# A change to a kernel

A Trainium2 kernel in Tile for eight cores. Each change is traced through the code before it is run; then its result is given, and at the end why.

## The inputs

From the reference program:

~~~python
kernel_name = 'mk_conv_preact_d2_conv_nhwc256_836ebb'
~~~

The reference program's inputs, by name, type and shape, before any split over the cores:

~~~text
x: bfloat16 [1, 128, 256, 256]
L0_conv_nonbatched_bias: bfloat16 [1, 8, 256, 256]
L0_conv_Wq: bfloat16 [256, 256]
L0_conv_Wk: bfloat16 [256, 256]
L0_conv_Wv: bfloat16 [256, 256]
L0_conv_Wg: bfloat16 [256, 256]
L0_conv_gating_bias: bfloat16 [256]
L0_conv_Wo: bfloat16 [256, 256]
L0_conv_bo: bfloat16 [256]
L1_conv_mask: bfloat16 [1, 128, 256]
L1_conv_nonbatched_bias: bfloat16 [1, 8, 256, 256]
L1_conv_w_qkv: bfloat16 [768, 256]
L1_conv_w_gate: bfloat16 [256, 256]
L1_conv_gating_bias: bfloat16 [256]
L1_conv_w_o: bfloat16 [256, 256]
L1_conv_b_o: bfloat16 [256]
~~~

## The kernel

This version passes the check below.

~~~python
import numpy as np
import concourse.libnrt as ln
from concourse import mybir
from concourse.kernels.custom_comms.operand import get_peer_info
BF = mybir.dt.bfloat16
F32 = mybir.dt.float32
AF = mybir.ActivationFunctionType
OP = mybir.AluOpType
AX = mybir.AxisListType
GROUPS = [list(range(8))]
SCALE = 32.0 ** -0.5
NROW = 16
NPAIR = 8
NU = 4 * NPAIR
REC_MAX = 2.0**8
REC_MIN = 2.0**-60
BIAS_SQ_MAX = 1600.0
LOGICAL = {a.logical: a for a in (ln.ArmIdentity(k, n=128) for k in range(128))}
def input_shard_spec():
    return {
        "x": (None, ("core_a", "core_b", "hbm"), None, None),
        "L1_conv_mask": (None, ("core_a", "core_b", "hbm"), None),
    }
def col(ap_1d, tile_, nc, eng):
    eng.dma_start(out=tile_, in_=ap_1d.rearrange("(k p) -> p k", p=128))
def kernel(tc, ins, outs):
    nc = tc.nc
    x = ins["x"]
    out = outs[0]
    const = tc.sbuf_pool(name="const", bufs=1)
    cp = const.__enter__()
    work_cm = tc.sbuf_pool(name="work", bufs=2)
    wk = work_cm.__enter__()
    ident = cp.tile([128, 128], BF, name="ident")
    grp = cp.tile([128, 128], F32, name="grp")
    ones_bf = cp.tile([128, 1], BF, name="ones_bf")
    nc.scalar.dma_start(out=ident[:], in_=nc.inline_tensor(np.eye(128, dtype=mybir.dt.np(BF)), name="c_ident")[:, :])
    g = np.kron(np.eye(16), np.ones((8, 8))).astype(np.float32) / (8.0 * 128 * 256)
    nc.scalar.dma_start(out=grp[:], in_=nc.inline_tensor(g, name="c_grp")[:, :])
    nc.vector.memset(ones_bf[:], 1.0)
    ones_r = cp.tile([1, 128], BF, name="ones_r")
    nc.gpsimd.memset(ones_r[:], 1.0)
    ones_f = cp.tile([128, 128], F32, name="ones_f")
    nc.gpsimd.memset(ones_f[:], 1.0)
    x1T = cp.tile([128, 2, NROW * 256], BF, name="x1T")
    expB1 = cp.tile([128, 8, 2, 256], BF, name="expB1")
    W1 = cp.tile([128, 5, 2, 256], BF, name="W1")
    em = cp.tile([128, 2, NROW], F32, name="em")
    bo_b = cp.tile([128, 256], BF, name="bo_b")
    vecs = cp.tile([128, 3, 2], BF, name="vecs")
    gbh = cp.tile([128, 2, 2], F32, name="gbh")
    rec0 = cp.tile([128, NROW * 2, 2, 4], F32, name="rec0")
    rec1 = cp.tile([128, NROW * 2, 2, 4], F32, name="rec1")
    st1 = cp.tile([128, 2, 2, NPAIR + 1], F32, name="st1")
    bmax = cp.tile([128, 4], F32, name="bmax")
    nrm = cp.tile([128, 2, 4], F32, name="nrm")
    l0_cm = tc.sbuf_pool(name="l0", bufs=1)
    lp = l0_cm.__enter__()
    xT = lp.tile([128, 2, NROW * 256], BF, name="xT")
    expB0 = lp.tile([128, 8, 2, 256], BF, name="expB0")
    W0 = lp.tile([128, 5, 2, 256], BF, name="W0")
    st_cm = tc.sbuf_pool(name="st", bufs=1)
    sp = st_cm.__enter__()
    x_nat = sp.tile([128, NROW, 2, 256], BF, name="x_nat")
    wn = sp.tile([128, 2, 5, 2, 256], BF, name="wn")
    bn = sp.tile([128, 2, 8, 2, 256], BF, name="bn")
    mk = sp.tile([NROW, 256], BF, name="mk")
    mke = sp.tile([NROW, 256], BF, name="mke")
    sst = sp.tile([128, 4], F32, name="sst")
    scr = sp.tile([128, 128], F32, name="scr")
    for a, b in ((0, 4), (4, 8), (8, 12), (12, 15), (15, 16)):
        nc.sync.dma_start(out=x_nat[:, a:b], in_=x[0, a:b].rearrange("r (p t) c -> p r t c", t=2))
    wsrc = [
        [ins["L0_conv_Wq"][:, :], ins["L0_conv_Wk"][:, :], ins["L0_conv_Wv"][:, :], ins["L0_conv_Wg"][:, :], ins["L0_conv_Wo"][:, :]],
        [
            ins["L1_conv_w_qkv"][0:256, :],
            ins["L1_conv_w_qkv"][256:512, :],
            ins["L1_conv_w_qkv"][512:768, :],
            ins["L1_conv_w_gate"][:, :],
            ins["L1_conv_w_o"][:, :],
        ],
    ]
    bsrc = [ins["L0_conv_nonbatched_bias"], ins["L1_conv_nonbatched_bias"]]
    def load_w(l, js=range(5)):
        return [nc.sync.dma_start(out=wn[:, l, j], in_=wsrc[l][j].rearrange("(b p) c -> p b c", p=128)) for j in js]
    def load_b(l, hs=((0, 4), (4, 8))):
        return [
            nc.sync.dma_start(out=bn[:, l, a:b], in_=bsrc[l][0, a:b].rearrange("h (p t) k -> p h t k", t=2)) for a, b in hs
        ]
    load_w(0, (0, 1))
    load_b(0, ((0, 4), (4, 6)))
    bo0 = cp.tile([128, 2], F32, name="bo0")
    psS_cm = tc.psum_pool(name="psS", bufs=2)
    psS = psS_cm.__enter__()
    psP_cm = tc.psum_pool(name="psP", bufs=3)
    psP = psP_cm.__enter__()
    psV_cm = tc.psum_pool(name="psV", bufs=1)
    psV = psV_cm.__enter__()
    ms_cm = tc.manual_schedule(engines={mybir.EngineType.PE, mybir.EngineType.Activation, mybir.EngineType.DVE})
    ms_cm.__enter__()
    zero = sp.tile([128, 512], BF, name="zero")
    nc.vector.memset(zero[:], 0.0)
    def warm_pe(n=1):
        warm = psV.tile([128, 512], F32, name="pv")
        for w in range(n):
            nc.tensor.matmul(warm[:], zero[:, 0:128], zero[:], start=True, stop=True)
    warm_pe(8)
    gram2 = psS.tile([128, 2, 2, 256], F32, name="S")
    sums2 = psS.tile([128, 2, 2, 256], F32, name="S")
    gram = [gram2[:, b].rearrange("p a b -> p (a b)") for b in range(2)]
    sums = [sums2[:, b].rearrange("p a b -> p (a b)") for b in range(2)]
    def ppt():
        return psP.tile([128, 512], F32, name="pp")
    def evac(eng, dst, src, scale=None):
        if eng == 0:
            nc.vector.tensor_copy(dst, src) if scale is None else nc.vector.tensor_scalar(dst, src, scale, None, OP.mult)
        else:
            nc.scalar.activation(dst, src, AF.Copy, scale=1.0 if scale is None else scale)
    def x_transposes(p, eng, bank=None):
        tv = (ppt()[:] if bank is None else bank).bitcast(BF).rearrange("p (b c) -> p b c", b=2)
        for b in range(2):
            for i in range(4):
                nc.tensor.transpose(tv[:, b, i * 128 : i * 128 + 128], x_nat[:, 2 * p + i // 2, i % 2, b * 128 : b * 128 + 128], ident[:])
        fin = lambda: evac(eng, xT[:, :, p * 512 : p * 512 + 512], tv)
        return fin() if bank is None else fin
    def prep_w(l, W, j, eng):
        n = min(2, 5 - j)
        tv = ppt()[:].bitcast(BF).rearrange("p (j k e) -> p j k e", j=2, k=2)
        for jj in range(n):
            for k in range(2):
                for b in range(2):
                    nc.tensor.transpose(tv[:, jj, k, b * 128 : b * 128 + 128], wn[:, l, j + jj, b, k * 128 : k * 128 + 128], ident[:])
        evac(eng, W[:, j : j + n], tv[:, 0:n], scale=0.5 if j == 4 else None)
    def prep_b(l, E, h, bank=None):
        tv = (ppt()[:] if bank is None else bank).bitcast(BF).rearrange("p (h k q) -> p h k q", h=2, k=2)
        for hh in range(2):
            for kt in range(2):
                for qt in range(2):
                    nc.tensor.transpose(tv[:, hh, kt, qt * 128 : qt * 128 + 128], bn[:, l, h + hh, qt, kt::2], ident[:])
        fin = lambda: nc.scalar.activation(E[:, h : h + 2], tv, AF.Exp)
        return fin() if bank is None else fin
    bsq = {}
    marks = {}
    def bias_sq(l, hb, after):
        b2 = sp.tile([128, 1024], BF, name=f"b2_{l}{hb}")
        v = bn[:, l, 2 * hb : 2 * hb + 2].rearrange("p h t k -> p (h t k)")
        sq = nc.gpsimd.tensor_tensor(b2[:], v, v, OP.mult)
        if after is not None:
            tc.add_manual_dep(
                sq.ins, after.ins.name, mybir.DependencyInfo(mybir.DependencyClass.Sync, mybir.DependencyReason.DATA), reason="fill the gap"
            )
        bsq[(l, hb)] = b2
    def bias_sq_end(part):
        pt = ppt()
        for hb in range(4 - 2 * part):
            for c in range(8):
                nc.tensor.matmul(
                    pt[:, hb * 8 + c : hb * 8 + c + 1], bsq[(part, hb)][:, c * 128 : c * 128 + 128], ones_bf[:], start=True, stop=True
                )
        return lambda: nc.vector.tensor_reduce(bmax[:, part : part + 1], pt[:, 0 : 32 - 16 * part], AX.X, OP.max)
    def bias_sq_act(l, hb):
        junk = sp.tile([128, 1024], BF, name="b2_act")
        v = bn[:, l, 2 * hb : 2 * hb + 2].rearrange("p h t k -> p (h t k)")
        nc.scalar.activation(junk[:], v, AF.Square, scale=40.0 / 70.0, accum_out=bmax[:, hb : hb + 1])
    for t in range(2 * NROW):
        for b in range(2):
            blk = x_nat[:, t // 2, t % 2, b * 128 : b * 128 + 128]
            nc.tensor.matmul(gram[b][:, 0:128], blk, blk, start=(t == 0), stop=(t == 31))
            nc.tensor.matmul(sums[b][:, 0:1], blk, ones_bf[:], start=(t == 0), stop=(t == 31))
    for b in range(2):
        nc.vector.tensor_copy(sst[:, b : b + 1], sums[b][:, 0:1])
        pay_last = nc.vector.scalar_tensor_tensor(scr[:], gram[b][:, 0:128], 1.0, ident[:], OP.mult, OP.mult, accum_out=sst[:, 2 + b : 3 + b])
    late = load_w(0, (2, 3)) + load_b(0, ((6, 8),)) + load_w(0, (4,))
    with nc.allow_non_contiguous_dma("small vectors"):
        for i, nm in enumerate(("L0_conv_gating_bias", "L0_conv_bo", "L1_conv_gating_bias")):
            late.append(nc.sync.dma_start(out=vecs[:, i], in_=ins[nm][:].rearrange("(k p) -> p k", p=128)))
    late.append(nc.sync.dma_start(out=bo_b[:], in_=ins["L1_conv_b_o"][:].unsqueeze(0).to_broadcast([128, 256])))
    late.append(nc.sync.dma_start(out=mk[:], in_=ins["L1_conv_mask"][0]))
    late += load_w(1) + load_b(1)
    for d in late:
        tc.add_manual_dep(
            d.ins, pay_last.ins.name, mybir.DependencyInfo(mybir.DependencyClass.Sync, mybir.DependencyReason.DATA), reason="load order"
        )
    def gather(l, payload):
        allst = cp.tile([128, 8, 4], F32, name=f"allst{l}")
        with tc.collective(replica_groups=GROUPS, shared_outs=[allst[:]], sems=1) as cc:
            cc.remote_dma_broadcast_einops(allst[:], payload, remote_sem=cc.sems[0], repeat="R p f -> S p R f")
            cc.wait_inc(cc.sems[0], 16, acquire=[allst[:]])
        return allst
    def stats(l, allst):
        tot = wk.tile([128, 4], F32, name="tot")
        nc.vector.tensor_reduce(tot[:], allst[:].rearrange("p r f -> p f r"), AX.X, OP.add)
        pt = ppt()
        nc.tensor.matmul(pt[:, 0:4], grp[:], tot[:], start=True, stop=True)
        mv = cp.tile([128, 2], F32, name=f"mv{l}")
        nc.vector.tensor_copy(mv[:], pt[:, 0:2])
        mvs[l] = mv
        var = wk.tile([128, 2], F32, name="var")
        nc.vector.scalar_tensor_tensor(var[:], mv[:], -1.0, mv[:], OP.mult, OP.mult)
        nc.vector.scalar_tensor_tensor(var[:], pt[:, 2:4], 1e-5, var[:], OP.add, OP.add)
        marks["pow"] = nc.gpsimd.tensor_tensor(nrm[:, l, 0:2], var[:], half[:], OP.pow)
    mvs = {}
    half = cp.tile([128, 2], F32, name="half")
    nc.gpsimd.memset(half[:], -0.5)
    allst0 = gather(0, sst[:])
    prep_w(0, W0, 0, 1)
    x_transposes(0, 0)
    spare = [psS.tile([128, 2, 2, 256], F32, name="S")[:].rearrange("p a b c -> p a (b c)") for _ in range(2)]
    evs = [prep_b(0, expB0, 0, spare[0][:, 0]), prep_b(0, expB0, 2, spare[0][:, 1])]
    for f in evs:
        f()
    stats(0, allst0)
    for hb in range(2):
        bias_sq(0, hb, marks["pow"])
    x_transposes(1, 0)
    evs = [prep_b(0, expB0, 4, spare[1][:, 0]), x_transposes(2, 1, spare[1][:, 1])]
    for f in evs:
        f()
    def vec_prep():
        nc.vector.tensor_scalar(gbh[:, 0], vecs[:, 0], 0.5, None, OP.mult)
        nc.vector.tensor_scalar(gbh[:, 1], vecs[:, 2], 0.5, None, OP.mult)
        nc.vector.tensor_copy(bo0[:], vecs[:, 1])
    def mask_exp():
        m1 = sp.tile([NROW, 256], F32, name="m1")
        nc.vector.tensor_scalar(m1[:], mk[:], -1.0, 1e9, OP.add, OP.mult)
        nc.scalar.activation(mke[:], m1[:], AF.Exp)
    def mask_prep():
        t = ppt()[:].bitcast(BF)
        for kt in range(2):
            nc.tensor.transpose(t[:, kt * 16 : kt * 16 + 16], mke[:, kt::2], ident[0:16, 0:16])
        return lambda: nc.vector.tensor_copy(em[:].rearrange("p k r -> p (k r)"), t[:, 0:32])
    def make_layer(l, src, W, E, rec, finish_pair, extra, tail):
        st = {}
        def get(p):
            return st.setdefault(p, {})
        def xn(p):
            d = get(p)
            d["xn"] = wk.tile([128, 2, 512], BF, name="xn")
            if p == 0:
                for c in (slice(0, 512),):
                    for k in range(2):
                        nc.vector.tensor_scalar(
                            d["xn"][:, k, c], src[:, k, c], mvs[l][:, k : k + 1], nrm[:, l, k : k + 1], OP.subtract, OP.mult
                        )
                nc.vector.scalar_tensor_tensor(nrm[:, l, 2:4], mvs[l][:], -1.0, nrm[:, l, 0:2], OP.mult, OP.mult)
                return
            for k in range(2):
                eng = nc.vector if l == 1 and k == 1 else nc.gpsimd
                marks["xn"] = eng.tensor_scalar(
                    d["xn"][:, k], src[:, k, 512 * p : 512 * p + 512], nrm[:, l, k : k + 1], nrm[:, l, 2 + k : 3 + k], OP.mult, OP.add
                )
        def proj_T(p, j, name, b, c0=0, n=512, eng=0):
            d = get(p)
            if name not in d:
                d[name] = wk.tile([128, 2, 512], BF, name=name)
            t = ppt()
            for k in range(2):
                nc.tensor.matmul(
                    t[:, 0:n], W[:, j, k, b * 128 : b * 128 + 128], d["xn"][:, k, c0 : c0 + n], start=(k == 0), stop=(k == 1)
                )
            dst = d[name][:, b, c0 : c0 + n]
            if j == 3:
                nc.scalar.activation(dst, t[:, 0:n], AF.Tanh, bias=gbh[:, l, b : b + 1], scale=0.5)
            else:
                evac(eng, dst, t[:, 0:n])
        def proj_V(p, half):
            d = get(p)
            if half == 0:
                d["v"] = wk.tile([128, 4, 8, 33], BF, name="v")
                if l == 0:
                    nc.gpsimd.memset(d["v"][:, :, :, 32:33], 1.0)
                else:
                    for r in range(2):
                        nc.vector.tensor_copy(
                            d["v"][:, 2 * r : 2 * r + 2, :, 32], em[:, :, 2 * p + r].unsqueeze(2).to_broadcast([128, 2, 8])
                        )
            t = ppt()
            for tt in range(2):
                for k in range(2):
                    c0 = half * 256 + tt * 128
                    nc.tensor.matmul(t[:, tt * 256 : tt * 256 + 256], d["xn"][:, k, c0 : c0 + 128], W[:, 2, k], start=(k == 0), stop=(k == 1))
            if l == 0:
                evac(
                    1 if half == 0 and p else 0,
                    d["v"][:, 2 * half : 2 * half + 2, :, 0:32],
                    t[:].rearrange("p (t h c) -> p t h c", t=2, h=8),
                )
            else:
                for tt in range(2):
                    dst = d["v"][:, 2 * half + tt, :, 0:32]
                    tv = t[:, tt * 256 : tt * 256 + 256].rearrange("p (h c) -> p h c", h=8)
                    e = em[:, tt, 2 * p + half : 2 * p + half + 1]
                    if half == 0 and p:
                        nc.scalar.activation(dst, tv, AF.Copy, scale=e)
                    else:
                        nc.vector.tensor_scalar(dst, tv, e, None, OP.mult)
        def qk(s):
            p, i = divmod(s, 4)
            row, hg = divmod(i, 2)
            d = get(p)
            S = [psS.tile([128, 2, 2, 256], F32, name="S") for _ in range(2)]
            for kt in range(2):
                for h4 in range(4):
                    a = 32 * h4
                    nc.tensor.matmul(
                        S[h4 // 2][:, h4 % 2, kt],
                        d["k"][a : a + 32, hg, row * 256 + kt * 128 : row * 256 + kt * 128 + 128],
                        d["q"][a : a + 32, hg, row * 256 : row * 256 + 256],
                        start=True,
                        stop=True,
                        tile_position=(a, 0),
                    )
            for half in range(2):
                P = wk.tile([128, 2, 2, 256], BF, name="P", bufs=4)
                nc.scalar.activation(P[:], S[half][:], AF.Exp, scale=SCALE)
                d[("P", i, half)] = P
        def mult(s, half):
            p, i = divmod(s, 4)
            hg = i % 2
            d = get(p)
            P = d.pop(("P", i, half))
            PB = wk.tile([128, 2, 2, 256], BF, name="PB", bufs=7)
            h0 = hg * 4 + half * 2
            eng = nc.gpsimd if half == 0 and 1 <= s else nc.vector
            marks["mult"] = eng.tensor_tensor(
                PB[:].rearrange("p a b c -> p (a b c)"),
                P[:].rearrange("p a b c -> p (a b c)"),
                E[:, h0 : h0 + 2].rearrange("p a b c -> p (a b c)"),
                OP.mult,
            )
            if eng is nc.gpsimd:
                marks["pool_mult"] = marks["mult"]
            d[("PB", i, half)] = PB
        def pv(s):
            p, i = divmod(s, 4)
            row, hg = divmod(i, 2)
            d = get(p)
            d["pv"] = psV.tile([128, 512], F32, name="pv")[:, 0:264].rearrange("p (t h c) -> p t h c", t=2, h=4)
            for h4 in range(4):
                PB = d[("PB", i, h4 // 2)]
                for qt in range(2):
                    for kt in range(2):
                        nc.tensor.matmul(
                            d["pv"][:, qt, h4],
                            PB[:, h4 % 2, kt, qt * 128 : qt * 128 + 128],
                            d["v"][:, 2 * row + kt, hg * 4 + h4],
                            start=(kt == 0),
                            stop=(kt == 1),
                        )
            rc = rec[:, (2 * p + row) * 2 + hg]
            nc.vector.reciprocal(rc, d["pv"][:, :, :, 32])
            if hg == 0:
                d["w"] = wk.tile([128, 2, 256], BF, name="w")
            nc.vector.tensor_tensor(
                d["w"][:, :, hg * 128 : hg * 128 + 128].rearrange("p t (h c) -> p t h c", h=4),
                d["pv"][:, :, :, 0:32],
                rc.unsqueeze(3).to_broadcast([128, 2, 4, 32]),
                OP.mult,
            )
            if hg == 1:
                d[("w", row)] = d["w"]
        def g1(p):
            d = get(p)
            d["g1"] = wk.tile([128, 2, 512], BF, name="g1")
            nc.vector.tensor_scalar(d["g1"][:], d["g"][:], 1.0, None, OP.add)
        def gate(p, row):
            d = get(p)
            w = d.pop(("w", row))
            wT = ppt()[:].bitcast(BF)[:, 0:512].rearrange("p (b q) -> p b q", b=2)
            for b in range(2):
                for qt in range(2):
                    nc.tensor.transpose(wT[:, b, qt * 128 : qt * 128 + 128], w[:, qt, b * 128 : b * 128 + 128], ident[:])
            if row == 0:
                d["gT"] = wk.tile([128, 2, 512], BF, name="gT")
            nc.vector.tensor_tensor(
                d["gT"][:, :, row * 256 : row * 256 + 256], wT, d["g1"][:, :, row * 256 : row * 256 + 256], OP.mult
            )
        fill = {}
        def build():
            def at(s, f):
                fill.setdefault(s, []).append(f)
            for p in range(NPAIR):
                b = 4 * p
                last = p == NPAIR - 1
                at(b - 3 if p else -1, lambda p=p: xn(p))
                if p == 0:
                    for n, name in enumerate(("q", "k")):
                        for blk, c0, when in ((0, 0, -1), (1, 0, 0), (0, 256, 1), (1, 256, 2)):
                            eng = l if n == 1 and when < 0 else 0
                            at(when, lambda n=n, name=name, blk=blk, c0=c0, eng=eng: proj_T(0, n, name, blk, c0, 256, eng))
                else:
                    at(b - 2, lambda p=p: proj_T(p, 0, "q", 0))
                    at(b - 2, lambda p=p: proj_T(p, 1, "k", 0, eng=1 if p == 1 else l))
                    at(b - 1, lambda p=p: proj_T(p, 0, "q", 1))
                    at(b - 1, lambda p=p: proj_T(p, 1, "k", 1, eng=int(p == 1 and l == 0)))
                at(b if p else 1, lambda p=p: proj_V(p, 0))
                at(b + 1, lambda p=p: proj_V(p, 1))
                at(b + 1, lambda p=p: proj_T(p, 3, "g", 0))
                at(b + (2 if last else 3), lambda p=p: proj_T(p, 3, "g", 1))
                if not (last and l == 1):
                    at(b + (3 if last else 4), lambda p=p: g1(p))
            for p in range(NPAIR):
                b = 4 * p
                last = p == NPAIR - 1
                fin = finish_pair(p, get)
                if not last:
                    at(b + 4, lambda p=p: gate(p, 0))
                    at(b + 6, lambda p=p: gate(p, 1))
                for k, f in fin:
                    at(k, f)
            for k, f in extra:
                at(k, f)
        def run(lo=-9, hi=999):
            if not fill:
                build()
            for s in range(max(lo, min(fill)), min(hi, NU - 1)):
                if s >= 0:
                    qk(s)
                if s >= 1:
                    mult(s - 1, 1)
                for f in fill.get(s, []):
                    f()
                if s >= 0:
                    mult(s, 0)
                if s >= 2:
                    pv(s - 2)
            if hi < NU:
                return
            assert max(fill) <= NU + 2
            tail(qk, mult, pv, gate, g1, get, fill)
        return run
    def fin0(p, get):
        def piece(b, c0, n, idx):
            d = get(p)
            t = ppt()
            for k in range(2):
                nc.tensor.matmul(
                    t[:, 0:n], W0[:, 4, k, b * 128 : b * 128 + 128], d["gT"][:, k, c0 : c0 + n], start=(k == 0), stop=(k == 1)
                )
            dst = slice(512 * p + c0, 512 * p + c0 + n)
            nc.vector.scalar_tensor_tensor(
                x1T[:, b, dst], t[:, 0:n], bo0[:, b : b + 1], xT[:, b, dst], OP.add, OP.add, accum_out=st1[:, 0, b, idx : idx + 1]
            )
        def square(b, c0, n, idx, eng=1):
            sq = lp.tile([128, 512], BF, name=f"sq{eng}")
            src = x1T[:, b, 512 * p + c0 : 512 * p + c0 + n]
            acc = st1[:, 1, b, idx : idx + 1]
            if eng:
                nc.scalar.activation(sq[:, 0:n], src, AF.Square, accum_out=acc)
            else:
                nc.vector.scalar_tensor_tensor(sq[:, 0:n], src, 1.0, src, OP.mult, OP.mult, accum_out=acc)
        b0 = 4 * p
        if p < NPAIR - 1:
            late = p == NPAIR - 2
            return [
                (b0 + (7 if late else 8), lambda: piece(0, 0, 512, p)),
                (b0 + (8 if late else 9), lambda: piece(1, 0, 512, p)),
                (b0 + (8 if late else 10), lambda: square(0, 0, 512, p)),
                (b0 + (9 if late else 12), lambda: square(1, 0, 512, p)),
            ]
        res = []
        for row in range(2):
            for b in range(2):
                res.append((NU + 1 + row, lambda b=b, row=row: piece(b, 256 * row, 256, p + row)))
            for b in range(2):
                res.append((NU + 1 + row, lambda b=b, row=row: square(b, 256 * row, 256, p + row, eng=0 if row and b else 1)))
        return res
    extra0 = [
        (0, lambda: prep_w(0, W0, 2, 0)),
        (0, lambda: prep_b(0, expB0, 6)),
        (0, vec_prep),
        (2, lambda: prep_w(0, W0, 4, 1)),
    ]
    extra0 += [(k, lambda i=i: x_transposes(3 + i, 0)) for i, k in enumerate((5, 9, 13, 17, 21))]
    def tail0(qk, mult, pv, gate, g1, get, fill):
        last = NU - 1
        def go(k):
            for f in fill.get(k, []):
                f()
        qk(last)
        mult(last - 1, 1)
        pv(last - 2)
        go(last)
        mult(last, 0)
        pv(last - 1)
        prep_w(1, W1, 0, 1)
        fill_s = psS.tile([128, 2, 2, 256], F32, name="S")[:, 0].rearrange("p a b -> p (a b)")
        def keep(n):
            for _ in range(n):
                nc.tensor.matmul(fill_s, W0[:, 4, 0, 0:128], W0[:, 0:2, 0], start=True, stop=True)
        keep(3)
        mult(last, 1)
        gate(NPAIR - 1, 0)
        go(last + 1)
        pv(last)
        go(last + 2)
        keep(3)
        gate(NPAIR - 1, 1)
        go(last + 3)
    make_layer(0, xT, W0, expB0, rec0, fin0, extra0, tail0)()
    for l, hb in ((0, 2), (0, 3)):
        bias_sq(l, hb, marks["pool_mult"])
    pay1 = wk.tile([128, 4], F32, name="pay1")
    nc.vector.tensor_reduce(pay1[:], st1[:].rearrange("p a b c -> p (a b) c"), AX.X, OP.add)
    allst1 = gather(1, pay1[:])
    prep_w(1, W1, 2, 0)
    prep_b(1, expB1, 0)
    prep_w(1, W1, 4, 1)
    mask_exp()
    warm_pe(4)
    stats(1, allst1)
    for hb in range(2):
        bias_sq(1, hb, marks["pow"])
    prep_b(1, expB1, 2)
    prep_b(1, expB1, 4)
    bias0_max = bias_sq_end(0)
    late1 = [(-1, lambda: mask_prep()()), (0, lambda: prep_b(1, expB1, 6)), (0, bias0_max), (2, lambda: bias_sq_act(1, 2)), (3, lambda: bias_sq_act(1, 3)), (2, lambda: bias_sq_end(1)())]
    oks = cp.tile([128, 3], F32, name="oks")
    def check(n, rec, a, b):
        rf = rec[:, a:b].rearrange("p a b c -> p (a b c)")
        okc = wk.tile([128, 256], F32, name="okc", bufs=1)
        oc = okc[:, 0 : (b - a) * 8]
        nc.vector.tensor_scalar(oc, rf, REC_MAX, None, OP.is_le)
        nc.vector.scalar_tensor_tensor(oc, rf, REC_MIN, oc, OP.is_ge, OP.mult, accum_out=oks[:, n : n + 1])
    def early_checks():
        check(1, rec1, 0, 24)
        bok = wk.tile([128, 2], F32, name="bok")
        nc.vector.tensor_reduce(bok[:, 0:1], bmax[:], AX.X, OP.max)
        nc.vector.tensor_scalar(bok[:, 1:2], bok[:, 0:1], BIAS_SQ_MAX, None, OP.is_le)
        nc.vector.tensor_tensor(oks[:, 0:1], oks[:, 0:1], bok[:, 1:2], OP.mult)
    late1 += [(4, lambda: check(0, rec0, 0, 32)), (26, early_checks)]
    sender = []
    send_flag = []
    tail_o = []
    flag_in = cp.tile([128, 1], F32, name="flag_in")
    flag_all = cp.tile([128, 8, 1], F32, name="flag_all")
    ov = out[0, :, :, :].rearrange("(g r) (p t) c -> p g r t c", r=NROW, t=2)
    chunks = [(2 * i, 0, 2) for i in range(NPAIR - 3)] + [(NROW - 6 + i, 0, 1) for i in range(3)] + [(NROW - 3 + r, t, 0) for r in range(3) for t in range(2)]
    def fin_piece(p, get, r):
        d = get(p)
        if r == 0:
            d["o"] = wk.tile([128, 1024], BF, name="o", bufs=2)
        t = ppt()
        for tt in range(2):
            c0 = r * 256 + tt * 128
            dst = t[:, tt * 256 : tt * 256 + 256]
            for k in range(2):
                nc.tensor.matmul(dst, d["gT"][:, k, c0 : c0 + 128], W1[:, 4, k], start=(k == 0), stop=False, skip_group_check=True)
            for k in range(2):
                nc.tensor.matmul(
                    dst[:, k * 128 : k * 128 + 128],
                    x1T[:, k, 512 * p + c0 : 512 * p + c0 + 128],
                    ident[:],
                    start=False,
                    stop=(k == 1),
                    skip_group_check=True,
                )
        nc.vector.tensor_tensor(
            d["o"][:, r * 512 : r * 512 + 512].rearrange("p (t c) -> p t c", t=2),
            t[:].rearrange("p (t c) -> p t c", t=2),
            bo_b[:].unsqueeze(1).to_broadcast([128, 2, 256]),
            OP.add,
        )
    def fin1(p, get):
        def piece(r):
            fin_piece(p, get, r)
        b0 = 4 * p
        if p < NPAIR - 3:
            return [
                (b0 + 5, lambda: piece(0)),
                (b0 + 8, lambda: piece(1)),
                (b0 + 9, lambda: sender[0](p, get(p)["o"][:])),
            ]
        if p == NPAIR - 1:
            return []
        ci = NPAIR - 3 + 2 * (p - (NPAIR - 3))
        res = [
            (b0 + 5, lambda: piece(0)),
            (b0 + 6, lambda: sender[0](ci, get(p)["o"][:, 0:512])),
        ]
        if p == NPAIR - 3:
            res += [
                (b0 + 8, lambda: piece(1)),
                (b0 + 8, lambda: sender[0](ci + 1, get(p)["o"][:, 512:1024])),
            ]
        return res
    def out_pre(p, r, t):
        nc.tensor.matmul(
            t.rearrange("p (t c) -> p t c", t=2),
            ones_r[:],
            bo_b[0:1, :].unsqueeze(1).to_broadcast([1, 2, 256]),
            start=True,
            stop=False,
            skip_group_check=True,
        )
        for tt in range(2):
            c0 = 512 * p + r * 256 + tt * 128
            for k in range(2):
                dst = t[:, tt * 256 + k * 128 : tt * 256 + k * 128 + 128]
                nc.tensor.matmul(dst, x1T[:, k, c0 : c0 + 128], ident[:], start=False, stop=False, skip_group_check=True)
    def out_row(d, r, t, o, engs, ci):
        for tt in range(2):
            c0 = r * 256 + tt * 128
            dst = t[:, tt * 256 : tt * 256 + 256]
            for k in range(2):
                nc.tensor.matmul(dst, d["gT"][:, k, c0 : c0 + 128], W1[:, 4, k], start=False, stop=(k == 1), skip_group_check=True)
        for tt in range(2):
            half = slice(256 * tt, 256 * tt + 256)
            evac(engs[tt], o[:, half], t[:, half])
            sender[0](ci + tt, o[:, half])
    def warm_pp(n):
        warm = ppt()
        for w in range(n):
            nc.tensor.matmul(warm[:], W1[:, 4, 0, 0:128], W1[:, 0:2, 0], start=True, stop=True)
    def tail1(qk, mult, pv, gate, g1, get, fill):
        last = NU - 1
        p6, p7 = NPAIR - 2, NPAIR - 1
        nch = len(chunks)
        d6, d7 = get(p6), get(p7)
        o13, o14, o15 = [wk.tile([128, 512], BF, name=f"o{r}", bufs=1) for r in (13, 14, 15)]
        tail_o.extend((o14, o15))
        warm_pp(1)
        qk(last)
        warm_pp(1)
        mult(last - 1, 1)
        g1(p7)
        pv(last - 2)
        mult(last, 0)
        t13, t14 = ppt()[:], ppt()[:]
        out_pre(p7, 0, t14)
        t15 = psS.tile([128, 2, 2, 256], F32, name="S")[:, 0].rearrange("p a b -> p (a b)")
        out_pre(p7, 1, t15)
        mult(last, 1)
        pv(last - 1)
        out_pre(p6, 1, t13)
        out_row(d6, 1, t13, o13, (1, 1), nch - 6)
        gate(p7, 0)
        pv(last)
        check(2, rec1, 24, 32)
        out_row(d7, 0, t14, o14, (1, 1), nch - 4)
        gate(p7, 1)
        okp = ppt()
        nc.tensor.matmul(okp[:, 0:3], ones_f[:], oks[:], start=True, stop=True)
        oksum = wk.tile([128, 1], F32, name="oksum")
        nc.vector.tensor_reduce(oksum[:], okp[:, 0:3], AX.X, OP.add)
        nc.vector.tensor_scalar(flag_in[:], oksum[:], 128.0 * 512, None, OP.not_equal)
        send_flag[0]()
        out_row(d7, 1, t15, o15, (1, 0), nch - 2)
    layer1 = make_layer(1, x1T, W1, expB1, rec1, fin1, late1, tail1)
    layer1(hi=4)
    ms_cm.__exit__(None, None, None)
    st_cm.__exit__(None, None, None)
    l0_cm.__exit__(None, None, None)
    rv_cm = tc.sbuf_pool(name="rv", bufs=1)
    rv = rv_cm.__enter__()
    recv = [rv.tile([128, 7, n * 512 or 256], BF, name=f"recv{i}") for i, (r0, t0, n) in enumerate(chunks)]
    with tc.collective(
        replica_groups=GROUPS, shared_outs=[t[:] for t in recv] + [flag_all[:]], sems=len(chunks) + 2
    ) as cc:
        def send(i, o):
            r0, t0, n = chunks[i]
            for arm in tc.SwitchCoreId([mybir.EngineType.Pool, mybir.EngineType.SP], n=128):
                r = arm.logical % 8
                base = arm.logical - r
                if r != 0:
                    peer = get_peer_info(arm.pa, LOGICAL[base].pa)
                    cc.remote_dma(
                        recv[i][:, r - 1, :],
                        o,
                        remote_sem=cc.sems[i],
                        pid=peer.peer_pid,
                        routing_id=peer.peer_routing_id,
                        dma_engine_mask=peer.peer_dma_mask,
                        local_sem=cc.sems[len(chunks) + 1] if i >= len(chunks) - 4 else None,
                    )
                    if i == len(chunks) - 1:
                        cc.wait_inc(
                            cc.sems[len(chunks) + 1],
                            4 * bin(peer.peer_dma_mask).count("1"),
                            acquire_for_writing=[t[:] for t in tail_o],
                            block_collective=True,
                        )
                else:
                    tot = 0
                    for rr in range(1, 8):
                        tot += bin(get_peer_info(LOGICAL[base + rr].pa, arm.pa).peer_dma_mask).count("1")
                    own = ov[:, 0, r0, t0] if n == 0 else ov[:, 0, r0 : r0 + n].rearrange("p r t c -> p r (t c)")
                    nc.sync.dma_start(out=own, in_=o if n == 0 else o.rearrange("p (r f) -> p r f", r=n))
                    cc.wait_inc(cc.sems[i], tot, acquire=[recv[i][:]])
                    if n == 0:
                        nc.sync.dma_start(out=ov[:, 1:8, r0, t0], in_=recv[i][:])
                    for rr in range(n):
                        nc.sync.dma_start(
                            out=ov[:, 1:8, r0 + rr].rearrange("p g t c -> p g (t c)"),
                            in_=recv[i][:, :, rr * 512 : rr * 512 + 512],
                        )
        ms_cm = tc.manual_schedule(
            engines={mybir.EngineType.PE, mybir.EngineType.Activation, mybir.EngineType.DVE, mybir.EngineType.Pool}
        )
        ms_cm.__enter__()
        sender.append(send)
        send_flag.append(
            lambda: cc.remote_dma_broadcast_einops(
                flag_all[:], flag_in[:], remote_sem=cc.sems[len(chunks)], repeat="R p f -> S p R f"
            )
        )
        layer1(lo=4)
        cc.wait_inc(cc.sems[len(chunks)], 16, acquire=[flag_all[:]])
        ms_cm.__exit__(None, None, None)
    flag_i = cp.tile([1, 1], mybir.dt.int32, name="flag_i")
    nc.vector.tensor_reduce(flag_i[:], flag_all[0:1].rearrange("p r f -> p (r f)"), AX.X, OP.max)
    rv_cm.__exit__(None, None, None)
    for c in (psV_cm, psP_cm, psS_cm, work_cm):
        c.__exit__(None, None, None)
    flag = nc.values_load(flag_i[0:1, 0:1], min_val=0, max_val=1)
    with tc.If(flag != 0):
        safe_path(tc, ins, out[0], dict(ident=ident, grp=grp, ones_bf=ones_bf, bo_b=bo_b, gbh=gbh, nrm=nrm, half=half, wsrc=wsrc, bsrc=bsrc))
    const.__exit__(None, None, None)
def local_stats(nc, x_nat, gram, sums, c, scr, sst):
    for t in range(2 * NROW):
        for b in range(2):
            blk = x_nat[:, t // 2, t % 2, b * 128 : b * 128 + 128]
            nc.tensor.matmul(gram[b][:, 0:128], blk, blk, start=(t == 0), stop=(t == 2 * NROW - 1))
            nc.tensor.matmul(sums[b][:, 0:1], blk, c["ones_bf"][:], start=(t == 0), stop=(t == 2 * NROW - 1))
    for b in range(2):
        nc.vector.tensor_copy(sst[:, b : b + 1], sums[b][:, 0:1])
        nc.vector.scalar_tensor_tensor(
            scr[:], gram[b][:, 0:128], 1.0, c["ident"][:], OP.mult, OP.mult, accum_out=sst[:, 2 + b : 3 + b]
        )
def safe_path(tc, ins, ov, c):
    nc = tc.nc
    ident = c["ident"]
    x = ins["x"]
    with tc.sbuf_pool(name="s_res", bufs=1) as rs:
        xs = rs.tile([128, NROW, 2, 256], BF, name="xs")
        wt = rs.tile([128, 5, 2, 256], BF, name="wt")
        bias = rs.tile([128, 8, 2, 256], BF, name="bias")
        bob = rs.tile([128, 2, 256], BF, name="bob")
        for r in range(NROW):
            nc.sync.dma_start(out=xs[:, r], in_=x[0, r].rearrange("(t p) c -> p t c", p=128))
        for l in range(2):
            if l == 1:
                with tc.psum_pool(name="s_st", bufs=1) as pst:
                    gram = [pst.tile([128, 512], F32, name=f"sg{b}") for b in range(2)]
                    sums = [pst.tile([128, 512], F32, name=f"ss{b}") for b in range(2)]
                    sst = rs.tile([128, 4], F32, name="s_sst")
                    scr = rs.tile([128, 128], F32, name="s_scr")
                    local_stats(nc, xs, gram, sums, c, scr, sst)
                    allst = rs.tile([128, 8, 4], F32, name="s_all")
                    with tc.collective(replica_groups=GROUPS, shared_outs=[allst[:]], sems=1) as cc:
                        cc.remote_dma_broadcast_einops(allst[:], sst[:], remote_sem=cc.sems[0], repeat="R p f -> S p R f")
                        cc.wait_inc(cc.sems[0], 16, acquire=[allst[:]])
                    tot = rs.tile([128, 4], F32, name="s_tot")
                    nc.vector.tensor_reduce(tot[:], allst[:].rearrange("p r f -> p f r"), AX.X, OP.add)
                    pt = pst.tile([128, 512], F32, name="s_pt")
                    nc.tensor.matmul(pt[:, 0:4], c["grp"][:], tot[:], start=True, stop=True)
                    mv = rs.tile([128, 2], F32, name="s_mv")
                    nc.vector.tensor_copy(mv[:], pt[:, 0:2])
                    var = rs.tile([128, 2], F32, name="s_var")
                    nc.vector.scalar_tensor_tensor(var[:], mv[:], -1.0, mv[:], OP.mult, OP.mult)
                    nc.vector.scalar_tensor_tensor(var[:], pt[:, 2:4], 1e-5, var[:], OP.add, OP.add)
                    nc.gpsimd.tensor_tensor(c["nrm"][:, 1, 0:2], var[:], c["half"][:], OP.pow)
                    nc.vector.scalar_tensor_tensor(c["nrm"][:, 1, 2:4], mv[:], -1.0, c["nrm"][:, 1, 0:2], OP.mult, OP.mult)
            with tc.sbuf_pool(name=f"s_wk{l}", bufs=2) as sw:
                safe_layer(tc, ins, c, l, rs, sw, xs, wt, bias, bob)
        with tc.sbuf_pool(name="s_rv", bufs=1) as rv:
            recv = rv.tile([128, 7, NROW * 512], BF, name="s_recv")
            tiny = rs.tile([128, 2], F32, name="s_tiny")
            tinyall = rs.tile([128, 8, 2], F32, name="s_tinyall")
            nc.vector.memset(tiny[:], 0.0)
            with tc.collective(replica_groups=GROUPS, shared_outs=[recv[:], tinyall[:]], sems=2) as cc:
                cc.remote_dma_broadcast_einops(tinyall[:], tiny[:], remote_sem=cc.sems[1], repeat="R p f -> S p R f")
                cc.wait_inc(cc.sems[1], 16, acquire=[tinyall[:]])
                for arm in tc.SwitchCoreId([mybir.EngineType.Pool, mybir.EngineType.SP], n=128):
                    r = arm.logical % 8
                    base = arm.logical - r
                    if r != 0:
                        peer = get_peer_info(arm.pa, LOGICAL[base].pa)
                        cc.remote_dma(
                            recv[:, r - 1, :],
                            xs[:].rearrange("p r t c -> p (r t c)"),
                            remote_sem=cc.sems[0],
                            pid=peer.peer_pid,
                            routing_id=peer.peer_routing_id,
                            dma_engine_mask=peer.peer_dma_mask,
                        )
                    else:
                        tot_inc = 0
                        for rr in range(1, 8):
                            tot_inc += bin(get_peer_info(LOGICAL[base + rr].pa, arm.pa).peer_dma_mask).count("1")
                        out = ov
                        for r0 in range(NROW):
                            nc.sync.dma_start(out=out[r0].rearrange("(t p) c -> p t c", p=128), in_=xs[:, r0])
                        cc.wait_inc(cc.sems[0], tot_inc, acquire=[recv[:]])
                        for g in range(7):
                            for r0 in range(NROW):
                                nc.sync.dma_start(
                                    out=out[(g + 1) * NROW + r0].rearrange("(t p) c -> p t c", p=128),
                                    in_=recv[:, g, r0 * 512 : r0 * 512 + 512].rearrange("p (t c) -> p t c", t=2),
                                )
def safe_layer(tc, ins, c, l, rs, sw, xs, wt, bias, bob):
    nc = tc.nc
    ident = c["ident"]
    nrm = c["nrm"]
    with tc.psum_pool(name=f"s_ps{l}", bufs=2) as ps, tc.psum_pool(name=f"s_pt{l}", bufs=2) as pst:
        def mm():
            return ps.tile([128, 512], F32, name="s_mm")
        def tr():
            return pst.tile([128, 1024], BF, name="s_tr")
        for j in range(5):
            wn = sw.tile([128, 2, 256], BF, name="s_wn")
            nc.sync.dma_start(out=wn[:], in_=c["wsrc"][l][j].rearrange("(b p) c -> p b c", p=128))
            t = tr()
            for k in range(2):
                for b in range(2):
                    nc.tensor.transpose(t[:, k * 256 + b * 128 : k * 256 + b * 128 + 128], wn[:, b, k * 128 : k * 128 + 128], ident[:])
            nc.vector.tensor_scalar(
                wt[:, j], t[:, 0:512].rearrange("p (k e) -> p k e", k=2), 0.5 if j == 4 else 1.0, None, OP.mult
            )
        nc.sync.dma_start(out=bias[:], in_=c["bsrc"][l][0].rearrange("h (t p) k -> p h t k", p=128))
        bo_src = ins["L0_conv_bo"] if l == 0 else ins["L1_conv_b_o"]
        nc.sync.dma_start(out=bob[:], in_=bo_src[:].unsqueeze(0).unsqueeze(0).to_broadcast([128, 2, 256]))
        for r in range(NROW):
            t = tr()
            for b in range(2):
                for tt in range(2):
                    nc.tensor.transpose(t[:, b * 256 + tt * 128 : b * 256 + tt * 128 + 128], xs[:, r, tt, b * 128 : b * 128 + 128], ident[:])
            xn = sw.tile([128, 2, 256], BF, name="s_xn")
            for b in range(2):
                nc.vector.tensor_scalar(
                    xn[:, b], t[:, b * 256 : b * 256 + 256], nrm[:, l, b : b + 1], nrm[:, l, 2 + b : 3 + b], OP.mult, OP.add
                )
            qkg = []
            for j in (0, 1, 3):
                p = mm()
                for b in range(2):
                    for k in range(2):
                        nc.tensor.matmul(p[:, b * 256 : b * 256 + 256], wt[:, j, k, b * 128 : b * 128 + 128], xn[:, k], start=(k == 0), stop=(k == 1))
                o = sw.tile([128, 2, 256], BF, name=f"s_q{j}")
                for b in range(2):
                    if j == 3:
                        nc.scalar.activation(o[:, b], p[:, b * 256 : b * 256 + 256], AF.Tanh, bias=c["gbh"][:, l, b : b + 1], scale=0.5)
                    else:
                        nc.vector.tensor_copy(o[:, b], p[:, b * 256 : b * 256 + 256])
                qkg.append(o)
            q, k_, g = qkg
            p = mm()
            for tt in range(2):
                for k in range(2):
                    nc.tensor.matmul(p[:, tt * 256 : tt * 256 + 256], xn[:, k, tt * 128 : tt * 128 + 128], wt[:, 2, k], start=(k == 0), stop=(k == 1))
            v = sw.tile([128, 2, 256], BF, name="s_v")
            nc.vector.tensor_copy(v[:], p[:].rearrange("p (t e) -> p t e", t=2))
            if l == 1:
                mk = sw.tile([128, 256], BF, name="s_mk")
                nc.sync.dma_start(out=mk[:], in_=ins["L1_conv_mask"][0, r].unsqueeze(0).to_broadcast([128, 256]))
                mb = sw.tile([128, 256], F32, name="s_mb")
                nc.vector.tensor_scalar(mb[:], mk[:], -1.0, 1e9, OP.add, OP.mult)
            for h in range(8):
                hb, ho = divmod(h, 4)
                a = 32 * ho
                lg = mm()
                lf = sw.tile([128, 2, 256], F32, name="s_lf")
                pr = sw.tile([128, 2, 256], BF, name="s_pr")
                mx = sw.tile([128, 2], F32, name="s_mx")
                sm = sw.tile([128, 2], F32, name="s_sm")
                for qt in range(2):
                    dst = lg[:, qt * 256 : qt * 256 + 256]
                    nc.tensor.matmul(
                        dst, q[a : a + 32, hb, qt * 128 : qt * 128 + 128], k_[a : a + 32, hb], start=True, stop=True, tile_position=(a, 0)
                    )
                    if l == 1:
                        nc.vector.scalar_tensor_tensor(lf[:, qt], dst, SCALE, mb[:], OP.mult, OP.add)
                        nc.vector.tensor_tensor(lf[:, qt], lf[:, qt], bias[:, h, qt], OP.add)
                    else:
                        nc.vector.scalar_tensor_tensor(lf[:, qt], dst, SCALE, bias[:, h, qt], OP.mult, OP.add)
                nc.vector.tensor_reduce(mx[:], lf[:], AX.X, OP.max, negate=True)
                for qt in range(2):
                    nc.scalar.activation(lf[:, qt], lf[:, qt], AF.Exp, bias=mx[:, qt : qt + 1], accum_out=sm[:, qt : qt + 1])
                nc.vector.reciprocal(sm[:], sm[:])
                for qt in range(2):
                    nc.vector.tensor_scalar(pr[:, qt], lf[:, qt], sm[:, qt : qt + 1], None, OP.mult)
                t = tr()
                for kt in range(2):
                    for qt in range(2):
                        nc.tensor.transpose(t[:, kt * 256 + qt * 128 : kt * 256 + qt * 128 + 128], pr[:, qt, kt * 128 : kt * 128 + 128], ident[:])
                pT = sw.tile([128, 2, 256], BF, name="s_pT")
                nc.vector.tensor_copy(pT[:], t[:, 0:512].rearrange("p (k q) -> p k q", k=2))
                w = mm()
                for qt in range(2):
                    for kt in range(2):
                        nc.tensor.matmul(w[:, qt * 32 : qt * 32 + 32], pT[:, kt, qt * 128 : qt * 128 + 128], v[:, kt, h * 32 : h * 32 + 32], start=(kt == 0), stop=(kt == 1))
                if h == 0:
                    wn_ = sw.tile([128, 2, 256], BF, name="s_w")
                nc.vector.tensor_copy(wn_[:, :, h * 32 : h * 32 + 32], w[:, 0:64].rearrange("p (t c) -> p t c", t=2))
            t = tr()
            for b in range(2):
                for qt in range(2):
                    nc.tensor.transpose(t[:, b * 256 + qt * 128 : b * 256 + qt * 128 + 128], wn_[:, qt, b * 128 : b * 128 + 128], ident[:])
            gT = sw.tile([128, 2, 256], BF, name="s_gT")
            nc.vector.scalar_tensor_tensor(
                gT[:].rearrange("p b q -> p (b q)"), g[:].rearrange("p b q -> p (b q)"), 1.0, t[:, 0:512], OP.add, OP.mult
            )
            p = mm()
            for tt in range(2):
                for k in range(2):
                    nc.tensor.matmul(p[:, tt * 256 : tt * 256 + 256], gT[:, k, tt * 128 : tt * 128 + 128], wt[:, 4, k], start=(k == 0), stop=(k == 1))
            tmp = sw.tile([128, 2, 256], F32, name="s_tmp")
            nc.vector.tensor_tensor(tmp[:], p[:].rearrange("p (t c) -> p t c", t=2), bob[:], OP.add)
            nc.vector.tensor_tensor(xs[:, r], tmp[:], xs[:, r], OP.add)
~~~

## The check

Each version is built for the chip and then run in the instruction-level simulator with its race detector on. The run must end, and the outputs must be finite and agree with the reference within bounds. A version can fail by a data race, a semaphore race, a deadlock, NaN or inf, wrong values, a read of memory that it has not written, or a refusal by the build. The simulator fills memory that was never written with NaN and refuses most reads of bytes that still belong to an earlier tile. Tile gives a tile its slot at its first write; tiles of one tag take their slots in the order in which the code first writes them, while other ready work may be reordered; a deadlock over slots is found when the kernel is built. The race detector takes semaphore waits and drains, with what follows from them, as order. Queue order serves between TensorE's matmuls and transposes, except in the row-tile case below; on another engine it does not order a compute instruction's write after an earlier compute instruction's read, whatever the distance. It also counts as data races, when nothing orders them, two engines on one PSUM bank and 32-partition quadrant, reads included; two matmuls from different row tiles of one tiling mode into one bank and quadrant; and two Pool instructions in which different Q7 cores both read or both write the same 16 partitions, the cores being counted from each operand's start partition. A wait on an engine's compute instruction covers its earlier compute instructions. Most reads of SBUF or PSUM bytes last written under another tensor's name are refused, padding included.

## Change 1, to the kernel above

~~~diff
--- before.py
+++ after.py
@@ -152,12 +152,13 @@
         bsq[(l, hb)] = b2
     def bias_sq_end(part):
         pt = ppt()
-        for hb in range(4 - 2 * part):
+        hbs = (0, 1, 2, 3) if part == 0 else (0, 1, 3)
+        for n, hb in enumerate(hbs):
             for c in range(8):
                 nc.tensor.matmul(
-                    pt[:, hb * 8 + c : hb * 8 + c + 1], bsq[(part, hb)][:, c * 128 : c * 128 + 128], ones_bf[:], start=True, stop=True
+                    pt[:, n * 8 + c : n * 8 + c + 1], bsq[(part, hb)][:, c * 128 : c * 128 + 128], ones_bf[:], start=True, stop=True
                 )
-        return lambda: nc.vector.tensor_reduce(bmax[:, part : part + 1], pt[:, 0 : 32 - 16 * part], AX.X, OP.max)
+        return lambda: nc.vector.tensor_reduce(bmax[:, part : part + 1], pt[:, 0 : 8 * len(hbs)], AX.X, OP.max)
     def bias_sq_act(l, hb):
         junk = sp.tile([128, 1024], BF, name="b2_act")
         v = bn[:, l, 2 * hb : 2 * hb + 2].rearrange("p h t k -> p (h t k)")
@@ -213,7 +214,7 @@
     for hb in range(2):
         bias_sq(0, hb, marks["pow"])
     x_transposes(1, 0)
-    evs = [prep_b(0, expB0, 4, spare[1][:, 0]), x_transposes(2, 1, spare[1][:, 1])]
+    evs = [prep_b(0, expB0, 4, spare[1][:, 0]), x_transposes(2, 1, psV.tile([128, 512], F32, name="pv")[:])]
     for f in evs:
         f()
     def vec_prep():
@@ -386,7 +387,7 @@
                 if p == 0:
                     for n, name in enumerate(("q", "k")):
                         for blk, c0, when in ((0, 0, -1), (1, 0, 0), (0, 256, 1), (1, 256, 2)):
-                            eng = l if n == 1 and when < 0 else 0
+                            eng = 0
                             at(when, lambda n=n, name=name, blk=blk, c0=c0, eng=eng: proj_T(0, n, name, blk, c0, 256, eng))
                 else:
                     at(b - 2, lambda p=p: proj_T(p, 0, "q", 0))
@@ -394,8 +395,8 @@
                     at(b - 1, lambda p=p: proj_T(p, 0, "q", 1))
                     at(b - 1, lambda p=p: proj_T(p, 1, "k", 1, eng=int(p == 1 and l == 0)))
                 at(b if p else 1, lambda p=p: proj_V(p, 0))
-                at(b + 1, lambda p=p: proj_V(p, 1))
-                at(b + 1, lambda p=p: proj_T(p, 3, "g", 0))
+                at(b + 1 if p else 2, lambda p=p: proj_V(p, 1))
+                at(b + 1 if p else 2, lambda p=p: proj_T(p, 3, "g", 0))
                 at(b + (2 if last else 3), lambda p=p: proj_T(p, 3, "g", 1))
                 if not (last and l == 1):
                     at(b + (3 if last else 4), lambda p=p: g1(p))
@@ -462,6 +463,8 @@
         for row in range(2):
             for b in range(2):
                 res.append((NU + 1 + row, lambda b=b, row=row: piece(b, 256 * row, 256, p + row)))
+            if row == 1:
+                res.append((NU + 2, lambda: bias_sq_act(1, 2)))
             for b in range(2):
                 res.append((NU + 1 + row, lambda b=b, row=row: square(b, 256 * row, 256, p + row, eng=0 if row and b else 1)))
         return res
@@ -498,7 +501,7 @@
         gate(NPAIR - 1, 1)
         go(last + 3)
     make_layer(0, xT, W0, expB0, rec0, fin0, extra0, tail0)()
-    for l, hb in ((0, 2), (0, 3)):
+    for l, hb in ((0, 2), (0, 3), (1, 0)):
         bias_sq(l, hb, marks["pool_mult"])
     pay1 = wk.tile([128, 4], F32, name="pay1")
     nc.vector.tensor_reduce(pay1[:], st1[:].rearrange("p a b c -> p (a b) c"), AX.X, OP.add)
@@ -509,12 +512,23 @@
     mask_exp()
     warm_pe(4)
     stats(1, allst1)
-    for hb in range(2):
+    for hb in (1, 3):
         bias_sq(1, hb, marks["pow"])
+    spare = psS.tile([128, 2, 2, 256], F32, name="S")[:].rearrange("p a b c -> p a (b c)")
     prep_b(1, expB1, 2)
-    prep_b(1, expB1, 4)
+    evs = [prep_b(1, expB1, 4, spare[:, 0]), prep_b(1, expB1, 6, spare[:, 1])]
+    for f in evs:
+        f()
     bias0_max = bias_sq_end(0)
-    late1 = [(-1, lambda: mask_prep()()), (0, lambda: prep_b(1, expB1, 6)), (0, bias0_max), (2, lambda: bias_sq_act(1, 2)), (3, lambda: bias_sq_act(1, 3)), (2, lambda: bias_sq_end(1)())]
+    warm_pe(1)
+    late1 = [
+        (-1, lambda: warm_pe(2)),
+        (-1, lambda: mask_prep()()),
+        (0, bias0_max),
+        (0, lambda: warm_pe(1)),
+        (1, lambda: warm_pe(1)),
+        (2, lambda: bias_sq_end(1)()),
+    ]
     oks = cp.tile([128, 3], F32, name="oks")
     def check(n, rec, a, b):
         rf = rec[:, a:b].rearrange("p a b c -> p (a b c)")
~~~

### Trace

1. Hunks in diff order.
 - `bias_sq_end`: block list `hbs`, (0,1,2,3) for part 0 and (0,1,3) for part 1; PSUM tag `pp`, columns `n * 8 + c`; result to `bmax[:, part]`.
 - `x_transposes(2, 1, ...)`: target changes from `spare[1][:, 1]` (tag `S`) to a `psV` tile (tag `pv`).
 - `eng = 0` for pair 0's projections: engine of one evacuation in layer 1.
 - `proj_V(0, 1)` and `proj_T(0, 3, "g", 0)` move from step 1 to step 2.
 - `fin0`: `bias_sq_act(1, 2)` added at NU + 2; writes `b2_act` and `bmax[:, 2]`.
 - `bias_sq` after layer 0 gains (1, 0); after `stats(1, ...)` the blocks become (1, 1) and (1, 3).
 - A new `S` tile `spare` for `prep_b(1, expB1, 4)` and `prep_b(1, expB1, 6)`; `warm_pe(1)` added.
 - `late1`: warm-ups added at -1, 0 and 1; `prep_b(..., 6)`, `bias_sq_act(1, 2)` and `bias_sq_act(1, 3)` removed.

2. `bias_sq_end` indices. Part 0: n = 0..3, c = 0..7, columns 0..31, and the reduce reads `pt[:, 0:32]`. Part 1: n = 0, 1, 2 for hb = 0, 1, 3, columns 0..23, and the reduce reads `0 : 24`. Every read column is written by a matmul with `start=True`. Keys (0,0) to (0,3) come from the `marks["pow"]` loop of layer 0 and the loop after layer 0. Keys (1,0), (1,1), (1,3) come from the loop after layer 0 and the loop over `(1, 3)`. All exist before `bias_sq_end(1)` runs at step 2 of layer 1. This closes.

3. New `pv` tile for `x_transposes(2, ...)`. It is [128, 512] F32, one 2 KiB bank; `.bitcast(BF)` gives 1024 columns and b = 2 blocks of 512, filled by 2 × 4 transposes of 128. The previous `pv` tile is that of `warm_pe(8)`, which only the PE touches. The next is `pv(0)` of layer 0, whose first write waits for the ScalarE evacuation by Tile's slot release. The evacuation in `evs` comes after both groups of transposes and before the layer, so no later instruction in the code is needed to free the slot. Closed.

4. Pair 0's moved projections. Does a reader come before step 2's fills? At s = 2, the order is `qk(2)`, `mult(1, 1)`, fills, `mult(2, 0)`, `pv(0)`. `pv(0)` has row 0 and reads `d["v"][:, 0:2]`, written by `proj_V(0, 0)` at step 1. Row 1 is first read by `pv(2)` at s = 4, after `proj_V(0, 1)` at step 2. `g` block 0 is written at step 2 and block 1 at step 3; `g1(0)` at step 4 reads both. In layer 1, `em` is written at -1 by `mask_prep()()`. All reads follow their writes in the code, and Tile tracks them.

5. `eng = 0` sends the first `k` evacuation of layer 1 to `tensor_copy` on VectorE, PSUM to SBUF bf16; the engine may read PSUM. Closed.

6. `bias_sq_act(1, 2)` at NU + 2. `tail0` calls `go(last + 3)`, and last + 3 = 31 + 3 = 34 = NU + 2, so it runs. It reads `bn[:, 1, 4:6]`, loaded by `load_b(1)`. `assert max(fill) <= NU + 2` holds. `st1` and `sq1` are untouched. Its accumulator writes `bmax[:, 2:3]` on ScalarE, an SBUF operand.

7. Pool squares and space. `bias_sq(1, 0, marks["pool_mult"])` reads `bn` and writes a tile of its own name, `b2_10`. The names in use become b2_00..b2_03, b2_10, b2_11, b2_13: one more 2 KiB tile than before. The pools const, work, l0 and st together come to about 190 KiB per partition against about 208 KiB, so the growth is small beside the margin. All operands start at partition 0, hence each Q7 core keeps its own 16 partitions.

8. New `spare` in `S`. It is [128, 2, 2, 256] F32, two banks; `spare[:, 0]` and `spare[:, 1]` take 1024 bf16 columns each. The transposes for h = 4 and h = 6 are emitted before either Exp, and both Exps come before `qk(0)` of layer 1 requests two `S` slots. The predecessor in that tag is `fill_s`, read by nobody. No slot cycle appears.

9. Warm-ups. `warm_pe` writes `pv` at counts 1, 2, 1, 1; the last is at step 1, before `pv(0)` at s = 2. Its operand `zero` belongs to `sp`, closed only after `layer1(hi=4)`. `bias0_max` still reads its `pp` tile at step 0, after the two `pp` tiles of the projections at -1, the one of `mask_prep` and the two at step 0. One slot is held and two rotate among tiles evacuated at once; the removed `prep_b` ahead of it takes one demand away.

10. Who writes each column of `bmax`? It is `cp.tile([128, 4], F32, name="bmax")` with no memset. Column 0: `bias_sq_end(0)`. Column 1: `bias_sq_end(1)`. Column 2: `bias_sq_act(1, 2)`. Column 3 was written solely by `accum_out=bmax[:, hb : hb + 1]` with hb = 3, from `(3, lambda: bias_sq_act(1, 3))`. That entry is gone, and block 3's squares now land in column 1 through `hbs`. Does the reader shrink to match? `early_checks`, at step 26 of layer 1, is unchanged: `nc.vector.tensor_reduce(bok[:, 0:1], bmax[:], AX.X, OP.max)`. It reads all four columns, so the fourth float of each of 128 partitions is read with no write on any schedule. Const is opened first and closed last, so no earlier tile supplies those bytes; they hold the simulator's NaN fill.

11. Weighing. Steps 2 to 9 show the regrouping, moved transposes and PSUM slots consistent. Step 10's fault does not depend on order: the last column of `bmax` lost its only writer while the reduction still covers it. The forecast is a refusal, or a NaN pickup, at `early_checks`, best described as a read of memory never written; NaN surfacing by name is the nearest alternative.

Verdict before the run: it reads memory that it has not written, or goes out of bounds (chance of passing: 4 in 100).

### Result

The version read memory that it had not written, or went out of bounds.

~~~text
concourse.bass_interp.WorkerFailure: Worker process crashed during simulation: 2 (exit code 1), 3 (exit code 1), 4 (exit code 1), 5 (exit code 1), 6 (exit code 1), 7 (exit code 1), 8 (exit code 1)
Worker 2 raised RuntimeError: Attempt to read data for sbuf tensor bmax_120 (id: 21) accessed memory that's partially uninitialized
(The other workers' errors are in this exception's `raised`, and on stderr.)
~~~

## Trying a fix

Step 10 found this fault: the message's partially uninitialized `bmax_120` is the [128, 4] tile `bmax`, of which `early_checks` reads column 3. Block 3's squares now go to column 1, so the repair has to narrow the reduction to the three written columns; workers 2 to 8 failed.

~~~diff
--- before.py
+++ after.py
@@ -540,5 +540,5 @@
         check(1, rec1, 0, 24)
         bok = wk.tile([128, 2], F32, name="bok")
-        nc.vector.tensor_reduce(bok[:, 0:1], bmax[:], AX.X, OP.max)
+        nc.vector.tensor_reduce(bok[:, 0:1], bmax[:, 0:3], AX.X, OP.max)
         nc.vector.tensor_scalar(bok[:, 1:2], bok[:, 0:1], BIAS_SQ_MAX, None, OP.is_le)
         nc.vector.tensor_tensor(oks[:, 0:1], oks[:, 0:1], bok[:, 1:2], OP.mult)
~~~

Columns 0, 1 and 2 are written by `bias_sq_end(0)`, `bias_sq_end(1)` and `bias_sq_act(1, 2)`, all ahead of step 26. They cover layer 0's blocks 0 to 3 and layer 1's blocks 0, 1, 3 and 2, so no bias block escapes the check. The patch adds no tile and no space. What remains is a race or other fault that the early stop hid, and steps 2 to 9 point to none. Chance of passing: 91 in 100.

The patched version passed the check.

The run confirms that `bmax[:, 0:3]` cures the fault: the reduction now covers exactly the written columns, and all bias blocks of both layers still reach the limit. It adds no order and gives up no part of the change. Narrowing is not the only possible repair: a memset of column 3 to 0.0 ahead of `early_checks` would give that read a writer too, and a zero cannot raise a maximum of squares. Column 3 stays allocated and unused; declaring `bmax` as [128, 3] would be the matching tidy-up. The run proves no hunk alone, and the patched version was not run on a chip.

## Why change 1 failed

The rule that decides the case is in the stated check: memory may not be read before it is written. Before the change, `bias_sq_act(1, 3)` filled the last column through `accum_out=bmax[:, hb : hb + 1]`, so the reduction over `bmax[:]` found a writer for each column.

By the code a chip would be harmed too: leftover bytes would enter the maximum. A large leftover would make `is_le` fail, lower `oks` and send all cores to `safe_path` without need; a small one would pass unseen.

The trace in hindsight. The forecast was right, and step 10 decided it by listing the writer of each `bmax` column and setting the list against the unchanged reader. Recounted, columns 0 to 31 and 0 to 23 in step 2, and 31 + 3 = 34 = NU + 2 in step 6, agree with the code. Step 7's "about 190 KiB" was stated without a sum; the build accepted the version, which settles the space doubt. The patched version passes with the moved transposes, the new `S` tile and the warm-ups unchanged, so the doubts of steps 3, 4, 8 and 9 are settled for the checker.

To carry over. When a change moves a partial result into another column of a shared statistics tile, list the writer of every column and compare that list with the range of each instruction that reads the tile.
